# A change to a kernel

A Trainium2 kernel in raw Bass. Each change is traced through the code before it is run; then its result is given, and at the end why.

## The inputs

From the reference program:

~~~python
kernel_name = 'mk_seq_preln_d1_jaxref_r4_d938a2'
_drawn_inputs = setup_inputs
def setup_inputs(seed: int=0):
    np.random.seed(seed)
    _w = jnp.asarray
    def _L0_attn_setup():
        import jax, jax.numpy as jnp
        import numpy as np
        H = 1024
        D = H // 4
        key = jax.random.key(seed)
        k1, k2, k3, k4, k5 = jax.random.split(key, 5)
        x = jax.random.normal(k1, (4, 1024, H), dtype=jnp.float32)
        s_in = 1.0 / np.sqrt(H)
        Wqkv = jax.random.normal(k2, (H, 3 * D), dtype=jnp.float32) * s_in
        bqkv = jax.random.normal(k3, (3 * D,), dtype=jnp.float32) * 0.01
        Wo = jax.random.normal(k4, (D, H), dtype=jnp.float32) * (1.0 / np.sqrt(D))
        bo = jax.random.normal(k5, (H,), dtype=jnp.float32) * 0.01
        return {'x': x, 'Wqkv': Wqkv, 'bqkv': bqkv, 'Wo': Wo, 'bo': bo}
    _L0_attn_in = _L0_attn_setup()
    def _L0_ffn_setup():
        import jax, jax.numpy as jnp
        import numpy as np
        HID, INT, LAT, NE, K = (1024, 2048, 512, 8, 2)
        LN_EPS = 1e-05
        def _layernorm(x, gamma, beta):
            mu = jnp.mean(x, axis=-1, keepdims=True)
            var = jnp.var(x, axis=-1, keepdims=True)
            return (x - mu) * jax.lax.rsqrt(var + LN_EPS) * gamma + beta
        key = jax.random.key(seed)
        ks = jax.random.split(key, 8)
        s = lambda d: 1.0 / np.sqrt(d)
        return {'hidden_states': jax.random.normal(ks[0], (4, 512, HID), jnp.float32), 'gate_w': jax.random.normal(ks[1], (HID, NE), jnp.float32) * s(HID), 'up_w': jax.random.normal(ks[2], (HID, INT), jnp.float32) * s(HID), 'down_w': jax.random.normal(ks[3], (INT, HID), jnp.float32) * s(INT), 'fc1_w': jax.random.normal(ks[4], (HID, LAT), jnp.float32) * s(HID), 'fc2_w': jax.random.normal(ks[5], (LAT, HID), jnp.float32) * s(LAT), 'expert_w': jax.random.normal(ks[6], (LAT, LAT), jnp.float32), 'ln_gamma': jnp.ones((HID,), jnp.float32), 'ln_beta': jnp.zeros((HID,), jnp.float32)}
    _L0_ffn_in = _L0_ffn_setup()
    _d = {'L0_attn_x': _L0_attn_in['x'], 'L0_attn_Wqkv': _L0_attn_in['Wqkv'], 'L0_attn_bqkv': _L0_attn_in['bqkv'], 'L0_attn_Wo': _L0_attn_in['Wo'], 'L0_attn_bo': _L0_attn_in['bo'], 'L0_ffn_gate_w': _L0_ffn_in['gate_w'], 'L0_ffn_up_w': _L0_ffn_in['up_w'], 'L0_ffn_down_w': _L0_ffn_in['down_w'], 'L0_ffn_fc1_w': _L0_ffn_in['fc1_w'], 'L0_ffn_fc2_w': _L0_ffn_in['fc2_w'], 'L0_ffn_expert_w': _L0_ffn_in['expert_w'], 'L0_ffn_ln_gamma': _L0_ffn_in['ln_gamma'], 'L0_ffn_ln_beta': _L0_ffn_in['ln_beta']}
    _x0 = _d['L0_attn_x']
    _d['L0_attn_x'] = jax.random.normal(jax.random.fold_in(jax.random.key(seed), 1), (2, 2048, 1024), dtype=_x0.dtype)
    del _x0
    return _d
def setup_inputs(seed=0):
    import zlib
    import numpy as np
    out = dict(_drawn_inputs(seed))
    spreads = {'L0_ffn_ln_gamma': (1.0, 0.2), 'L0_ffn_ln_beta': (0.0, 0.1)}
    factors = {'L0_attn_bqkv': 4.043, 'L0_attn_bo': 5.323}
    for name, (base, spread) in spreads.items():
        noise = np.random.default_rng([zlib.crc32(name.encode()), seed]).standard_normal(out[name].shape)
        drawn = base * np.exp(spread * noise) if base else spread * noise
        out[name] = jnp.asarray(drawn.astype(out[name].dtype))
    for name, factor in factors.items():
        out[name] = (out[name] * factor).astype(out[name].dtype)
    return out
~~~

## The kernel

This version passes the check below. Parts that the changes do not touch are left out, as marked.

~~~python
import concourse.bass as bass
from concourse import mybir
from contextlib import ExitStack
F32 = mybir.dt.float32
F16 = mybir.dt.float16
U32 = mybir.dt.uint32
ALU = mybir.AluOpType
ACT = mybir.ActivationFunctionType
AX = mybir.AxisListType
RMAX = bass.bass_isa.ReduceOp.max
HI, LO = 0, 1
PRODUCTS = ((HI, HI), (HI, LO), (LO, HI))
P = 128
BANK = 512
# ... lines 15 to 17 left out
QKV_SHIFT = 21
# ... lines 19 to 24 left out
C_BIAS, C_EXP, C_Y, C_SHARED, C_GATE, C_ROUTED, C_SQUARE = range(7)
# ... lines 26 to 30 left out
        self.eng, self.sem = eng, sem
# ... lines 32 to 36 left out
        self.eng, self.sem, self.base, self.n = eng, sem, 0, 0
# ... lines 38 to 42 left out
    def hold(self, held):
        held(self.sem, self.base + self.n)
# ... lines 45 to 49 left out
def first_turn(i):
    return isinstance(i, int) and i == 0
# ... lines 52 to 58 left out
def power_scale(dve, steps, scale, amax):
    bits = scale.bitcast(U32)
    steps.link(dve.tensor_scalar(bits, amax.bitcast(U32), 0x7F800000, None, ALU.bitwise_and))
    steps.link(dve.tensor_scalar(bits, bits, float(97 << 23), float(190 << 23), ALU.max, ALU.min))
    steps.link(dve.tensor_scalar(bits, bits, -1.0, float(268 << 23), ALU.mult, ALU.add))
# ... lines 64 to 66 left out
class Arena:
# ... lines 68 to 70 left out
    def __call__(self, at, shape, dtype):
# ... lines 72 to 75 left out
        assert at % 4 == 0 and at + n * size <= self.SIZE
# ... lines 77 to 82 left out
KB = 1024
AT = dict(
    qkv=0,
    wraw=0,
    wq=96 * KB, hT=120 * KB, x=152 * KB, hn=168 * KB, qk32=176 * KB, v32=184 * KB, raw=188 * KB,
    OT=96 * KB, o32=100 * KB, xr=104 * KB, PT=120 * KB, pp=152 * KB, p32=168 * KB, wo=176 * KB, bo=184 * KB,
    wst=188 * KB, wsp=196 * KB,
    c_hT=0, c_x0=16 * KB, c_hn0=24 * KB, c_hS=0, c_wlat=48 * KB, c_lat=80 * KB, c_hn=88 * KB, c_x=96 * KB, c_acc=104 * KB,
    c_rS=120 * KB, c_p32=168 * KB, c_gamma=176 * KB, c_beta=180 * KB, c_a32=184 * KB, c_r32=188 * KB,
    c_s32=(200 * KB, 184 * KB), c_xres=(28 * KB, 196 * KB),
# ... lines 93 to 100 stand in the diff
def attention_inputs(nc, ctx, dm, dram, keep):
    TOK, S, H, D, TB, TILES = (dm[n] for n in ("TOK", "S", "H", "D", "TB", "TILES"))
    KC = H // P
    NBLK = TOK // TB
    NQK = 2 * D // P
    assert NQK == TILES and H == 2 * BANK and NBLK % 2 == 0 and NBLK >= 4
    place, scales, consts, graw, amall = (keep[n] for n in ("place", "scales", "consts", "graw", "amall"))
    sb = lambda n, s, d: ctx.enter_context(nc.sbuf_tensor("a_" + n, s, d))
    sem = lambda n: ctx.enter_context(nc.semaphore("a_" + n))
# ... lines 110 to 122 left out
    assert len(RAWS) == TILES and 2 * RAW_W * 4 <= Arena.SIZE - AT["raw"]
# ... lines 124 to 126 left out
    x = place(AT["x"], [TILES, H], F32)
    hn = place(AT["hn"], [2, 2, H], F16)
# ... lines 129 to 182 left out
        hold = Holder(sync, held_sp)
# ... lines 184 to 223 left out
    def pool_program(pool):
# ... lines 225 to 236 left out
        pool.tensor_scalar(wq[:, HI, KC - W_POOL:, :], wlast, 1.0, 1.0, ALU.mult, ALU.mult).then_inc(pool_steps, 1)
# ... lines 238 to 247 left out
    def act_program(act):
# ... lines 249 to 256 left out
        def hi_tile(b, u, t):
# ... lines 258 to 262 left out
            nc.scalar.activation(hn[:, t % 2, HI, :], x[:, t, :], ACT.Copy).then_inc(hn_hi, 1)
        def evac_tile(b, t):
# ... lines 265 to 267 left out
            for dst in (qk32[:, t % 2, :], qkv_block(kind, HI, c, b)):
                nc.scalar.activation(dst, bank(BANK_QK + t), ACT.Identity, bias=bcol[:, t:t + 1],
                                     scale=2.0 ** -QKV_SHIFT).then_inc(qk_free, 1)
# ... lines 271 to 305 left out
    def evac_v_block(dve, steps, b):
        dve.wait_ge(v_ready, TILES * b + TILES)
        dve.scalar_tensor_tensor(v32, pV, 2.0 ** -QKV_SHIFT,
                                 brow.rearrange("p (a n) -> p a n", a=1).to_broadcast([P, TILES, D]),
                                 ALU.mult, ALU.add).then_inc(v_free, 1)
        dve.wait_ge(v_free, b + 2)
        rows = v32.rearrange("p t n -> p (t n)")
# ... lines 313 to 326 left out
    def dve_program(dve):
        steps = Steps(dve, dve_steps)
        hold = Holder(dve, held_dve)
# ... lines 330 to 334 left out
        def norm_tile(b, t):
# ... lines 336 to 343 left out
            dve.tensor_scalar(x[:, t, :], x[:, t, :], m[:, 0:1], r, ALU.subtract, ALU.mult).then_inc(normed, 1)
# ... lines 345 to 360 left out
        dve.tensor_scalar(bcol[:], bcol[:], consts[:, C_BIAS:C_BIAS + 1], None, ALU.mult).then_inc(bias_scaled, 1)
        dve.tensor_scalar(brow, brow, consts[:, C_BIAS:C_BIAS + 1], None, ALU.mult).then_inc(bias_scaled, 1)
# ... lines 363 to 365 left out
        for k in range(KC - W_POOL):
            dve.wait_ge(w_hi, k + 1)
            dve.scalar_tensor_tensor(wq[:, LO, k, :], wraw[:, k, :], scales[:, S_QKV:S_QKV + 1],
                                     wq[:, HI, k, :], ALU.mult, ALU.subtract).then_inc(w_split, 1)
# ... lines 370 to 472 left out
def attention(nc, ctx, dm, dram, keep, inputs, mix):
    TOK, S, H, D, NE = (dm[n] for n in ("TOK", "S", "H", "D", "NE"))
    INT, LAT = dm["INT"], dm["LAT"]
    DC, KCH, SB = D // P, S // P, S // BANK
    R = 2 * P
    PAIRS, PER_BATCH = TOK // R, S // R
    HALVES = H // BANK
    KC = H // P
# ... lines 481 to 484 left out
    sem = lambda n: ctx.enter_context(nc.semaphore("b_" + n))
# ... lines 486 to 488 left out
    p32 = place(AT["p32"], [S], F32)
# ... lines 490 to 513 left out
    x1_out = keep["x1_out"]
# ... lines 515 to 546 left out
    def sync_program(sync):
        hold = Holder(sync, held_sp)
        def after_first():
            hold(inputs.v_split, 1)
            sync.dma_start(bo, dram["bo"].rearrange("(a n) -> a n", a=1).to_broadcast([P, H])).then_inc(bo_in, 16)
        for n in range(4):
            sync.sem_inc(x1_out[n], 16)
        def body(g, u, score, pv, out, mid):
            for t in range(2):
# ... lines 556 to 566 left out
                if out:
                    hold(x1_ready, 2 * g + t - 3)
                    sync.dma_start(tile(x1_d, g - 2, t), xr[:, this, :]).then_inc(x1_out[this], 16)
# ... lines 570 to 574 left out
    def pool_program(pool):
        hold = Holder(pool, held_pool)
# ... lines 577 to 579 left out
        def parts_of(s, scale, at, hi, lo, free):
            pool.tensor_scalar(wst[:, s, :], wst[:, s, :], scale, 1.0, ALU.mult, ALU.mult).then_inc(pool_steps, 1)
            hold(pool_steps, at + 1)
            free()
            pool.tensor_scalar(hi, wst[:, s, :], 1.0, 1.0, ALU.mult, ALU.mult).then_inc(pool_steps, 1)
# ... lines 585 to 594 left out
        rows = lambda v: lambda j: v[bass.ds(j, 1)].rearrange("a p n -> (a p) n")
# ... lines 596 to 614 left out
        for count, src, (pattern, sizes), dst, c in jobs:
            scale = scales[:, c:c + 1]
# ... lines 617 to 632 left out
    def act_program(act):
        act.sem_inc(s_free, SB)
        act.sem_inc(o_free, 1)
        def body(g, u, score, pv, out, mid):
# ... lines 637 to 645 left out
            if pv:
                act.wait_ge(pv_ready, g)
                act.wait_ge(o_split, g)
                nc.scalar.activation(o32, pO, ACT.Copy, scale=2.0 ** -PROB_SHIFT).then_inc(o_free, 1)
                act.wait_ge(o_free, g + 1)
                nc.scalar.activation(OT[:, 1 - u, HI, :, :], o32, ACT.Copy).then_inc(o_hi, 1)
        turns(act, body, mid=lambda n, t: mix.act_mid(act, n, t), between=lambda: mix.act_fuse(act))
    def dve_program(dve):
# ... lines 654 to 687 left out
        def body(g, u, score, pv, out, mid):
            for t in range(2):
                if score:
# ... lines 691 to 707 left out
                    dve.tensor_scalar(pp[:, t, HI, :], p32, rp[:], None, ALU.mult).then_inc(p_hi, 1)
                    dve.wait_ge(p_hi, 2 * g + t + 1)
                    dve.scalar_tensor_tensor(pp[:, t, LO, :], p32, rp[:], pp[:, t, HI, :],
                                             ALU.mult, ALU.subtract).then_inc(p_free, 1)
                    assert steps.n == PER_TILE + (SCALE_STEPS if very_first else 0)
                if out:
                    row = xr[:, 2 * u + t, :]
                    dve.wait_ge(x_in[2 * u + t], 16 * (g // 2))
                    for h in range(HALVES):
                        half = xr[:, 2 * u + t, h * BANK:(h + 1) * BANK]
                        dve.wait_ge(y_ready, 4 * g + 2 * t + h - 7)
                        dve.scalar_tensor_tensor(half, bank(BANK_Y + h), consts[:, C_Y:C_Y + 1], half,
                                                 ALU.mult, ALU.add).then_inc(y_free, 1)
# ... lines 721 to 729 left out
        turns(dve, body, mid_first=mid_first, after_first=lambda: inputs.dve_last(dve, steps),
              after_second=lambda: dve.wait_ge(bo_in, 16), before=lambda: mix.dve_before(dve),
# ... lines 732 to 777 left out
def mixture(nc, ctx, dm, dram, keep):
    TOK, S, H, TB, TILES, INT, LAT, NE = (dm[n] for n in ("TOK", "S", "H", "TB", "TILES", "INT", "LAT", "NE"))
    KC, JU, JL, LC = H // P, INT // P, LAT // P, LAT // P
    NBLK, HALVES = TOK // TB, H // BANK
    PAIRS = TOK // (2 * P)
    FUSED = LC * HALVES
    CP, LP = JU // 2, JL // 2
    UP = CP + LP
    HT, HALF = TILES // 2, TB // 2
    RING = len(RING_AT)
# ... lines 788 to 792 left out
    assert HALVES == 2 and TILES == 4 and NE == 8 and JL == 4 and KH * P == BANK
    place, consts, scales, gate, bank, psum = (keep[n] for n in ("place", "consts", "scales", "gate", "bank", "psum"))
    pv_ready, x1_out, gate_split, w_out = (keep[n] for n in ("pv_ready", "x1_out", "gate_split", "w_out"))
    sb = lambda n, s, d: ctx.enter_context(nc.sbuf_tensor("c_" + n, s, d))
    sem = lambda n: ctx.enter_context(nc.semaphore("c_" + n))
# ... lines 798 to 800 left out
    OWN, SUM = 3, 4
    M1, M2, M6, M7, M5, M3, M4 = range(7)
    LEFT = {M1: A11 - 1, M2: A12 - 1, M3: OWN + S4, M4: A22 - 1, M5: OWN + S1, M6: OWN + S2, M7: OWN + S3}
# ... lines 804 to 811 left out
    w2 = [w.rearrange("p (h a n) -> p h a n", h=2, a=2) for w in ring]
    pairs = [place(at, [2, 2, BANK], F32) for at in PAIRS_AT]
    units = [place(at, [2, 2, BANK], F16) for at in UNITS_AT]
    hT = place(AT["c_hT"], [2, KC, TB], F16)
    hS = place(AT["c_hS"], [2, OWN + SUM, KH, HALF], F16)
    rS = place(AT["c_rS"], [CP, 2, OWN + SUM, HALF], F16)
    rP = place(AT["c_rS"], [CP, 2, 4, HALF], F16)
    lat = place(AT["c_lat"], [JL, 2, TB], F16)
    wlat = place(AT["c_wlat"], [LC, 2, H], F16)
    acc = place(AT["c_acc"], [TILES, H], F32)
    r32 = place(AT["c_r32"], [2, 4, HALF], F32)
    p32 = place(AT["c_p32"], [2, 4, HALF], F32)
# ... lines 824 to 826 left out
    c2 = place(AT["c_c2"], [LC, 2, H], F16)
    m32 = place(AT["c_m32"], [2, BANK], F32)
    x0 = place(AT["c_x0"], [2, H], F32)
    hn0 = place(AT["c_hn0"], [2, 2, H], F16)
    x = place(AT["c_x"], [4, BANK], F32)
    hn = place(AT["c_hn"], [2, SUM, BANK], F16)
    xres = [place(at, [H], F32) for at in AT["c_xres"]]
    gamma = place(AT["c_gamma"], [H], F32)
    beta = place(AT["c_beta"], [H], F32)
# ... lines 836 to 850 left out
    cols2, cols1 = slice(0, BANK), slice(BANK, H)
    c11, c12, c21, c22 = (acc[:, second, cols1], acc[:, second, cols2], acc[:, first, cols1], acc[:, first, cols2])
    product_banks = lambda m: psum[:, HT * (m % 4):HT * (m % 4) + HT, :]
    u_bank = lambda p, q: bank(PER_U * (p % 2) + q)
    u_half = lambda p, q: u_bank(p, q).rearrange("p (c n) -> p c n", c=2)
    pG = bank(BANK_G)[:, 0:TILES * 2 * NE].rearrange("p (t e) -> p t e", t=TILES)
    e_in, c2_in, gb_in = sem("e_in"), sem("c2_in"), sem("gb_in")
# ... lines 858 to 864 stand in the diff
    hT_in = [sem(f"hT_in{t}") for t in range(TILES)]
    hS_in = sem("hS_in")
    xres_in = [sem(f"xres_in{s}") for s in range(2)]
# ... lines 868 to 872 left out
    slot_used, u_free, u_two, u_added = sem("slot_used"), sem("u_free"), sem("u_two"), sem("u_added")
    squared, own_hi, own_lo, summed, sum_hi, sum_lo = (sem(n) for n in (
        "squared", "own_hi", "own_lo", "summed", "sum_hi", "sum_lo"))
    lat_split, m1_copied, d_added, rt_ready, rt_added = (sem(n) for n in (
        "lat_split", "m1_copied", "d_added", "rt_ready", "rt_added"))
# ... lines 878 to 885 left out
    PLAIN_TILES = JU + JL
    FIRST_SLOTS = PLAIN_TILES + JU
    FIRST_PAIRS = FIRST_SLOTS // 2
    FIRST_FREED = 2 * JL + JU + 2 * JL
    FREED = UP + LP
    ADDS = 3
    SUMMED = 4 * CP + 2 * SUM
# ... lines 893 to 898 stand in the diff
    d_slot = lambda m, q: U_SLOTS + m * PER_M + q
    used_up_to = lambda i, n: n + 1 if first_turn(i) else SLOTS * i - (SLOTS - FIRST_SLOTS) + n + 1
    copied_up_to = lambda i, p: FIRST_FREED + FREED * (i - 1) + (p + 1 if p <= CP else p + 2)
    use_of = lambda i, n: n if first_turn(i) else FIRST_SLOTS + SLOTS * (i - 1) + n
    slot_of = lambda i, n: use_of(i, n) % RING
    moved_up_to = lambda i, n: 16 * (use_of(i, n) // RING + 1)
# ... lines 905 to 912 left out
    pair_tiles = lambda p: (p, p + CP) if p < CP else (p - CP, p - CP + LP) if p < UP else (p - UP, p - UP + CP)
    lat_tile = lambda n: pair_tiles(n // 2)[n % 2]
    def pair_scale(p):
# ... lines 916 to 922 stand in the diff
            else:
                src, dst = down_rows[j], pairs[s][:, u].rearrange("p h n -> p (h n)")
            sync.dma_start(dst, src).then_inc(pair_in[s], 16)
    def store_own(sync, p):
        to = dram["ws_in"][p] if p < UP else dram["ws_out"][p - UP]
        one, two = 2 * p % RING, (2 * p + 1) % RING
        if p < UP:
            sync.dma_start(to[:, 0:2 * H], ring[one]).then_inc(slot_moved[one], 16)
            sync.dma_start(to[:, 2 * H:3 * H], ring[two][:, H:2 * H]).then_inc(slot_moved[two], 16)
        else:
            sync.dma_start(to[:, 0:H], ring[one][:, H:2 * H]).then_inc(slot_moved[one], 16)
            sync.dma_start(to[:, H:3 * H], ring[two]).then_inc(slot_moved[two], 16)
# ... lines 935 to 967 stand in the diff
        if n < U_SLOTS:
            which = U_LOADS[n % PER_U]
            count = len(range(7)[which])
# ... lines 971 to 976 left out
    def send(sync, hold, b, r):
        at, n, q = OWN * (r % 2), PARTS[r], r // 2
        for a, ready in ((HI, hn_hi), (LO, hn_ready)):
            hold(ready, TILES * b + r + 1)
            sync.dma_start_transpose(
                hS[:, a, at:at + n].rearrange("p s k n -> p (s k) n")[:, :, q * P:(q + 1) * P],
                hn[:, a, 0:n].rearrange("p s n -> p (s n)")).then_inc(hS_in, 16)
# ... lines 984 to 986 left out
    def sync_ahead(sync, n):
        hold = Holder(sync, held_sp)
        if n < TILES:
            for a, ready in ((HI, hn_hi), (LO, hn_ready)):
# ... lines 991 to 994 left out
        if n == TILES:
# ... lines 996 to 1000 left out
            for a in (HI, LO):
                for c in range(LC):
                    sync.dma_start_transpose(eT[:, a, :, c * P:(c + 1) * P], ws_e[c // 2, :, a, c % 2, :]
                                             ).then_inc(e_in, 16)
            for p in range(AT_ONCE // 2):
                load_pair(sync, p)
# ... lines 1007 to 1013 stand in the diff
            store_own(sync, p)
    def sync_program(sync):
        hold = Holder(sync, held_sp)
        for v, n in ((gamma, "ln_gamma"), (beta, "ln_beta")):
            sync.dma_start(v, dram[n].rearrange("(a n) -> a n", a=1).to_broadcast([P, H])).then_inc(gb_in, 16)
# ... lines 1019 to 1026 left out
        def rows(b, q):
# ... lines 1028 to 1030 left out
        def refill(i, n):
            hold(slot_used, used_up_to(i, n))
            if first_turn(i):
                hold(slot_moved[slot_of(i, n)], moved_up_to(i, n))
            ahead, end = n + RING, FIRST_SLOTS if first_turn(i) else SLOTS
            if ahead < end:
                load_slot(sync, i, ahead)
            elif i < NBLK - 1:
                load_slot(sync, i + 1, ahead - end)
        def first_body():
            rows(1, 0)
            for p in range(FIRST_PAIRS):
# ... lines 1043 to 1052 stand in the diff
                if p == 13:
                    send(sync, hold, 1, 1)
                    rows(1, 1)
                if p in (15, 17):
                    send(sync, hold, 1, 2 + (p - 15) // 2)
# ... lines 1058 to 1073 stand in the diff
        def body(i, last):
            if not last:
                hold(hn_ready, TILES * i + TILES)
                rows(i + 1, 0)
            for n in range(SLOTS):
# ... lines 1079 to 1084 stand in the diff
                    if n == U_SLOTS - 1:
                        send(sync, hold, i + 1, 0)
                    if n == 43:
                        send(sync, hold, i + 1, 1)
                        rows(i + 1, 1)
# ... lines 1090 to 1101 left out
    def pool_program(pool):
        def differences(b, q):
            at = SUMMED * (b - 1) + SUM * q
            pool.wait_ge(hn_ready, TILES * b + 2 * q + 1)
            pool.tensor_tensor(x[:, H11], x[:, H12], x[:, H11], ALU.subtract).then_inc(summed, 1)
            pool.tensor_tensor(x[:, H12], x[:, H22], x[:, H12], ALU.subtract).then_inc(summed, 1)
            pool.wait_ge(summed, at + 1)
            pool.tensor_tensor(x[:, H22], x[:, H22], x[:, H11], ALU.subtract).then_inc(summed, 1)
# ... lines 1110 to 1116 stand in the diff
                pool.tensor_tensor(x1, x0, x1, ALU.add).then_inc(pair_summed, 1)
                pool.tensor_tensor(x0, y0, x0, ALU.subtract).then_inc(pair_summed, 1)
                pool.wait_ge(pair_summed, 4 * p + 1)
                pool.tensor_tensor(y0, x1, y0, ALU.subtract).then_inc(pair_summed, 1)
# ... lines 1121 to 1128 left out
                pool.tensor_tensor(x1, x0, x1, ALU.subtract).then_inc(pair_summed, 1)
        def first_body():
            for p in range(FIRST_PAIRS):
                pair_sums(p)
# ... lines 1133 to 1139 stand in the diff
                r, s = r32[:, c % 2], s32[c % 2]
                if half == 0:
                    pool.wait_ge(squared, CP * i + c + 1)
                    pool.wait_ge(sum_lo, CP * (i - 1) + c + 1)
# ... lines 1144 to 1150 left out
            for p in range(UP):
# ... lines 1152 to 1154 left out
                pool.wait_ge(u_free, copied_up_to(i, p))
# ... lines 1156 to 1163 left out
    def sqrt_tile(act, n):
        act.wait_ge(var_ready, n + 1)
        nc.scalar.activation(std[:], mv[:, 1:2], ACT.Sqrt, bias=epsc[:, 0:1], scale=2.0 ** (-2 * FF_SHIFT)
# ... lines 1167 to 1170 left out
    def act_fuse(act):
        act.sem_inc(f_free, 2)
        act.sem_inc(u_free, 2 * JL)
        act.sem_inc(g_free, 1)
        for m in range(FUSED):
            act.wait_ge(f_ready, m + 1)
            act.wait_ge(f_split, m + 1)
            nc.scalar.activation(m32[:, m % 2, :], bank(BANKS_F[m % 2]), ACT.Copy, scale=2.0 ** -FUSE_SHIFT
                                 ).then_inc(f_free, 1)
            if m >= FUSED - AT_ONCE:
                split_hi(act, m - FUSED + AT_ONCE)
    def act_program(act):
        def gate_logits(i):
            act.wait_ge(g_ready, i + 1)
            act.wait_ge(route_ready, i + 1)
            nc.scalar.activation(g16[:], pG, ACT.Copy).then_inc(g_free, 1)
        def part(b, r):
# ... lines 1188 to 1191 left out
            if not (first_turn(b - 1) and r == 0):
                act.wait_ge(hS_in, 32 * (TILES * (b - 1) + r))
            n = PARTS[r]
            nc.scalar.activation(hn[:, HI, 0:n], x[:, 4 - n:], ACT.Copy).then_inc(hn_hi, 1)
        def out_std(i):
            for t in range(TILES):
                act.wait_ge(yvar_ready, TILES * i + t + 1)
                nc.scalar.activation(ystd[:], ymv[:, 1:2], ACT.Sqrt, bias=epsc[:, 1:2],
                                     scale=consts[:, C_SQUARE:C_SQUARE + 1]).then_inc(ystd_ready, 1)
        def first_body():
            gate_logits(0)
            for p in range(FIRST_PAIRS):
                if p < CP:
                    act.wait_ge(own_lo, p + 1)
                for u in range(2):
                    n = 2 * p + u
                    if p < CP:
                        act.wait_ge(slot_used, n + 1)
                        nc.scalar.activation(p32[:, p % 2].rearrange("p (u h) n -> p u (h n)", u=2)[:, u],
                                             bank(BANKS_U[n % 4]), ACT.Relu, scale=2.0 ** -UP_SHIFT).then_inc(u_free, 1)
                    elif p < UP:
                        act.wait_ge(slot_used, n + 1)
                        act.wait_ge(lat_split, n - JU + 1)
                        for dst in (a32[:, n % 2, :], lat[:, lat_tile(n), HI, :]):
                            nc.scalar.activation(dst, bank(BANKS_U[n % 4]), ACT.Copy, scale=2.0 ** -LAT_SHIFT
                                                 ).then_inc(u_free, 1)
                        if u == 0:
                            sqrt_tile(act, TILES + p - CP)
# ... lines 1220 to 1242 stand in the diff
                nc.scalar.activation(rS[:, c, HI, 0:OWN, :], r32[:, c % 2, 4 - OWN:, :], ACT.Copy).then_inc(own_hi, 1)
            def sum_parts(c):
                act.wait_ge(summed, SUMMED * i - 4 * CP + 4 * c + 4)
                nc.scalar.activation(rS[:, c, HI, OWN:, :], s32[c % 2], ACT.Copy).then_inc(sum_hi, 1)
            def copy_first(p):
# ... lines 1248 to 1253 stand in the diff
                shift = UP_SHIFT if p < CP else LAT_SHIFT
                nc.scalar.activation(r32[:, p % 2, 0:2], u_half(p, 0), ACT.Copy, scale=2.0 ** -shift).then_inc(u_free, 1)
            def latent_parts(q):
                act.wait_ge(u_added, ADDS * (UP * (i - 1) + CP + q + 1))
                nc.scalar.activation(lat[:, q::LP, HI, :].rearrange("p u (h n) -> p h u n", h=2),
                                     r32[:, q % 2].rearrange("p (h u) n -> p h u n", u=2), ACT.Copy).then_inc(u_free, 1)
            gate_logits(i)
            for p in range(UP):
                if 1 <= p <= CP:
                    own_parts(p - 1)
                elif p > CP:
# ... lines 1265 to 1277 left out
            nc.scalar.activation(c12, product_banks(M1), ACT.Copy).then_inc(m1_copied, 1)
# ... lines 1279 to 1288 left out
    def norm_stats(dve, steps, wait, rows):
        dve.wait_ge(*wait)
        for h in range(2):
            steps.done(dve.bn_stats(stats[:, h, :], rows[:, h * BANK:(h + 1) * BANK]))
        steps.hold(Holder(dve, held_dve))
        dve.bn_aggr(mv[:], stats[:]).then_inc(var_ready, 1)
    def norm_rows(dve, steps, t):
# ... lines 1296 to 1298 left out
        steps.link(dve.tensor_scalar(x0[:, s, :], x0[:, s, :], mv[:, 0:1], rstd[:], ALU.subtract, ALU.mult))
# ... lines 1300 to 1303 left out
        dve.tensor_tensor(hn0[:, s, LO, :], x0[:, s, :], hn0[:, s, HI, :], ALU.subtract).then_inc(hn_ready, 1)
    def dve_before(dve):
        steps = Steps(dve, dve_steps)
        dve.sem_inc(f_split, 2)
        dve.sem_inc(own_lo, 2)
        dve.sem_inc(sum_lo, 2)
        dve.sem_inc(lat_split, 2)
        dve.sem_inc(rt_added, R_TILES)
# ... lines 1312 to 1314 left out
        assert steps.n == BEFORE
# ... lines 1316 to 1324 left out
    def dve_fuse(dve):
        steps = Steps(dve, dve_steps)
        steps.at(BEFORE + NORM * TILES)
        for m in range(FUSED):
# ... lines 1329 to 1331 left out
            dve.tensor_tensor(wlat[:, c, LO, h], m32[:, m % 2, :], wlat[:, c, HI, h], ALU.subtract).then_inc(f_split, 1)
# ... lines 1333 to 1335 left out
    def dve_route(dve, steps, i):
        hold = Holder(dve, held_dve)
# ... lines 1338 to 1345 left out
        dve.tensor_scalar(route[:], rsum[:], consts[:, C_GATE:C_GATE + 1], consts[:, C_ROUTED:C_ROUTED + 1],
                          ALU.mult, ALU.mult).then_inc(route_ready, 1)
    def dve_program(dve):
        steps = Steps(dve, dve_steps)
        steps.at(BEFORE + NORM * TILES + FUSED)
        for n in range(4):
            dve.wait_ge(x1_out[n], 16 * (PAIRS // 2 + 1))
        dve.sem_inc(out_ready, 2)
        dve.wait_ge(gb_in, 32)
        steps.link(dve.tensor_scalar(gamma, gamma, consts[:, C_SHARED:C_SHARED + 1], None, ALU.mult))
# ... lines 1356 to 1361 left out
        def next_rows(i, s):
            steps.at(start + i * PER_BLOCK + NORM_S * s + (ROUTE if s >= 2 else 0) + 2)
            rows = x[:, 2 * (s % 2):2 * (s % 2) + 2, :]
            dve.wait_ge(std_ready, TILES * (i + 1) + s + 1)
            steps.link(dve.reciprocal(rstd[:], std[:]))
            dve.tensor_scalar(rows, rows, mv[:, 0:1], rstd[:], ALU.subtract, ALU.mult).then_inc(normed, 1)
        def next_part(i, r):
            n = PARTS[r]
            dve.wait_ge(hn_hi, TILES * (i + 1) + r + 1)
            dve.tensor_tensor(hn[:, LO, 0:n], x[:, 4 - n:], hn[:, HI, 0:n], ALU.subtract).then_inc(hn_ready, 1)
        def routing(i, last):
            steps.at(start + i * PER_BLOCK + (0 if last else 2 * NORM_S))
            dve_route(dve, steps, i)
            assert steps.n == ROUTE
        def routed(i, last):
            steps.at(start + i * PER_BLOCK + ROUTE + (0 if last else NORM_S * TILES))
            for t in range(TILES):
                for h in range(HALVES):
                    n = HALVES * t + h
                    part = acc[:, t, h * BANK:(h + 1) * BANK]
                    if first_turn(i):
                        dve.wait_ge(acc_copied, HALVES * D0_LAST.index(t) + h + 1)
                    dve.wait_ge(rt_ready, R_TILES * i + n + 1)
                    dve.scalar_tensor_tensor(part, bank(BANKS_R[n]), route[:, t:t + 1], part, ALU.mult, ALU.add
                                             ).then_inc(rt_added, 1)
                    dve.wait_ge(rt_added, R_TILES * (i + 1) + n + 1)
# ... lines 1388 to 1392 left out
                steps.link(dve.scalar_tensor_tensor(row, row, ymv[:, 0:1], gamma, ALU.subtract, ALU.mult))
                dve.wait_ge(ystd_ready, TILES * i + t + 1)
                steps.link(dve.reciprocal(yrstd[:], ystd[:]))
                steps.link(dve.scalar_tensor_tensor(row, row, yrstd[:], beta, ALU.mult, ALU.add))
                dve.wait_ge(xres_in[t % 2], 16 * (2 * i + t // 2 + 1))
                dve.tensor_tensor(row, row, xres[t % 2], ALU.add).then_inc(out_ready, 1)
            assert steps.n == OUT * TILES
        def first_body():
            for p in range(FIRST_PAIRS):
                for u in range(2):
                    n = 2 * p + u
                    if CP <= p < UP:
                        dve.wait_ge(u_free, 2 * JL + JU + 2 * (n - JU) + 2)
                        dve.tensor_tensor(lat[:, lat_tile(n), LO, :], a32[:, n % 2, :], lat[:, lat_tile(n), HI, :],
                                          ALU.subtract).then_inc(lat_split, 1)
# ... lines 1408 to 1420 stand in the diff
                    next_stats(0, p - CP + 1)
                if p == CP + 1:
                    routing(0, False)
# ... lines 1424 to 1427 left out
                if p == 13:
                    next_stats(0, 2)
                elif p == 14:
# ... lines 1431 to 1436 stand in the diff
                dve.tensor_tensor(rS[:, c, LO, 0:OWN, :], r32[:, c % 2, 4 - OWN:, :], rS[:, c, HI, 0:OWN, :], ALU.subtract
                                  ).then_inc(own_lo, 1)
            def sum_parts(c):
                dve.wait_ge(sum_hi, CP * (i - 1) + c + 1)
                dve.tensor_tensor(rS[:, c, LO, OWN:, :], s32[c % 2], rS[:, c, HI, OWN:, :], ALU.subtract
                                  ).then_inc(sum_lo, 1)
            def latent_parts(q):
                dve.wait_ge(u_free, copied_up_to(i, CP + q) + 1 if q == 0 else FIRST_FREED + FREED * i)
                dve.tensor_tensor(lat[:, q::LP, LO, :].rearrange("p u (h n) -> p h u n", h=2),
                                  r32[:, q % 2].rearrange("p (h u) n -> p h u n", u=2),
                                  lat[:, q::LP, HI, :].rearrange("p u (h n) -> p h u n", h=2), ALU.subtract
                                  ).then_inc(lat_split, 1)
            for p in range(UP):
# ... lines 1450 to 1452 left out
                at = ADDS * (UP * (i - 1) + p)
                if 1 <= p <= CP:
                    own_parts(p - 1)
                elif p > CP:
                    latent_parts(p - CP - 1)
                dve.wait_ge(u_two, UP * (i - 1) + p + 1)
                dve.wait_ge(slot_used, used_up_to(i, PER_U * p + 1))
                dve.scalar_tensor_tensor(r[:, 2:4], u_half(p, 1), 2.0 ** -shift, r[:, 0:2], ALU.mult, ALU.add
# ... lines 1461 to 1463 left out
                dve.scalar_tensor_tensor(r[:, 0:2], u_half(p, 2)[:, 0:1].to_broadcast([P, 2, HALF]), 2.0 ** -shift, odd,
                                         ALU.mult, ALU.add).then_inc(u_added, 1)
# ... lines 1466 to 1469 left out
                dve.scalar_tensor_tensor(ends, u_half(p, 3), 2.0 ** -shift, ends, ALU.mult, ALU.add).then_inc(u_added, 1)
                if p < CP:
                    rows = r.rearrange("p q n -> p (q n)")
                    dve.wait_ge(u_added, at + 3)
                    dve.scalar_tensor_tensor(rows, rows, 0.0, rows, ALU.max, ALU.mult).then_inc(squared, 1)
# ... lines 1475 to 1521 left out
    def pe_gate(pe, i):
# ... lines 1523 to 1527 left out
        else:
            pe.wait_ge(hS_in, 32 * TILES * i)
            pe.wait_ge(rt_added, R_TILES * i + 2)
# ... lines 1531 to 1536 left out
        for t in range(TILES):
            rows = rows_of(t)
# ... lines 1539 to 1542 left out
    def pe_program(pe):
        pe.wait_ge(f_split, 2 + FUSED)
        def routed_tiles(i):
            pe.wait_ge(lat_split, 2 + JL + LP * i)
            for n in range(R_TILES):
# ... lines 1548 to 1552 left out
                products(nc, bank(BANKS_R[n]), lambda a, k: lat[:, k, a, t * P:(t + 1) * P],
                         lambda a, k: wlat[:, k, a, cols], JL).then_inc(rt_ready, 1)
        def first_body():
            for n in range(PLAIN_TILES):
                pe.wait_ge(part_lo, n + 1)
                if n >= 4:
                    pe.wait_ge(u_free, 2 * JL + n - 3)
                products(nc, bank(BANKS_U[n % 4]), lambda a, k: w1[n % RING][:, k // KH, a, k % KH, :],
                         lambda a, k: hT[:, a, k, :], KC).then_inc(slot_used, 1)
            pe.wait_ge(own_lo, CP + 2)
            pe.wait_ge(g_free, 2)
            for j in range(JU):
                pe.wait_ge(part_lo, PLAIN_TILES + j + 1)
                for t in (D0_LAST if j == JU - 1 else (2, 3, 0, 1)):
                    if j == 0 and t == 0:
                        pe.wait_ge(u_free, FIRST_FREED)
# ... lines 1569 to 1578 left out
            pe.wait_ge(bank_done, R_TILES)
# ... lines 1580 to 1582 left out
        def body(i, last):
            def weights(n):
                pe.wait_ge(slot_moved[slot_of(i, n)], moved_up_to(i, n))
            for p in range(UP):
                if p == 0:
                    pe.wait_ge(rt_added, R_TILES * i + 6)
                elif p == 1:
                    pe.wait_ge(rt_added, R_TILES * (i + 1))
                    pe.wait_ge(g_free, i + 2)
                else:
                    pe.wait_ge(u_added, ADDS * (UP * (i - 1) + p - 1))
# ... lines 1594 to 1601 left out
            pe.wait_ge(own_lo, CP * (i + 1) + 2)
            pe.wait_ge(sum_lo, CP * i + 2)
            for m in range(7):
                if m < 4:
                    pe.wait_ge(u_added, ADDS * (UP * (i - 1) + CP + 1 + m // 2))
# ... lines 1607 to 1634 left out
def program(nc, x, Wqkv, bqkv, Wo, bo, gate_w, up_w, down_w, fc1_w, fc2_w, expert_w, ln_gamma, ln_beta, out):
    B, S, H = x.shape
    D, INT, LAT, NE = Wo.shape[0], up_w.shape[1], fc1_w.shape[1], gate_w.shape[1]
    TOK = B * S
    dm = dict(TOK=TOK, S=S, H=H, D=D, INT=INT, LAT=LAT, NE=NE, TB=BANK, TILES=BANK // P)
    dram = dict(
# ... lines 1641 to 1644 left out
        ws_in=nc.dram_tensor("ws_in", [(INT + LAT) // (2 * P), P, 7 * H], F16).ap(),
        ws_out=nc.dram_tensor("ws_out", [INT // (2 * P), P, 7 * H], F16).ap(),
# ... lines 1647 to 1649 left out
    with ExitStack() as ctx:
        sb = lambda n, s, d: ctx.enter_context(nc.sbuf_tensor(n, s, d))
        sem = lambda n: ctx.enter_context(nc.semaphore(n))
        arena = sb("arena", [P, Arena.SIZE // 4], F32)
        place = Arena(arena)
        psum = ctx.enter_context(nc.psum_tensor("psum", [P, 8, BANK], F32))
        keep = dict(
# ... lines 1657 to 1660 left out
            gate_split=sem("gate_split"), x1_out=[sem(f"x1_out{n}") for n in range(4)],
# ... lines 1662 to 1706 left out
~~~

## The check

Each version is built for the chip and then run in the instruction-level simulator with its race detector on. The run must end, and the outputs must be finite and agree with the reference within bounds. A version can fail by a data race, a semaphore race, a deadlock, NaN or inf, wrong values, a read of memory that it has not written, or a refusal by the build. The simulator fills memory that was never written with NaN and refuses most reads of bytes that still belong to an earlier tile.

## Change 1, to the kernel above

~~~diff
--- before.py
+++ after.py
@@ -93,8 +93,8 @@
     c_c2=16 * KB, c_eT=32 * KB, c_m32=40 * KB,
 )
 RING_AT = tuple(n * KB for n in (44, 64, 68, 72, 76, 32, 36, 40))
-PAIRS_AT = tuple(n * KB for n in (188, 196, 152, 160))
-UNITS_AT = tuple(n * KB for n in (104, 108, 112, 116))
+PAIRS_AT = tuple(n * KB for n in (188, 196, 152, 160, 168))
+UNITS_AT = tuple(n * KB for n in (104, 108, 112, 116, 28, 184, 80, 84, 88, 92))
 BANK_QK, BANK_V = 0, 4
 BANK_S, BANK_O, BANK_Y = 0, 4, 5
 BANKS_F, BANKS_U, BANK_G, BANKS_R = (7, 0), (0, 1, 2, 3), 7, (6, 7, 0, 1, 2, 3, 4, 5)
@@ -858,7 +858,7 @@
     pair_in = [sem(f"pair_in{s}") for s in range(len(PAIRS_AT))]
     part_hi, part_lo, pair_summed, unit_hi, unit_lo = (sem(n) for n in (
         "part_hi", "part_lo", "pair_summed", "unit_hi", "unit_lo"))
-    unit_out = [sem(f"unit_out{s}") for s in range(len(UNITS_AT))]
+    unit_out = [sem(f"unit_out{s}") for s in range(4)]
     bank_done, acc_copied = sem("bank_done"), sem("acc_copied")
     slot_moved = [sem(f"slot_moved{s}") for s in range(RING)]
     x_in = [sem(f"x_in{s}") for s in range(2)]
@@ -893,6 +893,15 @@
     ADDED = 7
     R_TILES = TILES * HALVES
     AT_ONCE = 4
+    LATE_PAIRS = 2
+    IN_TIME = FIRST_PAIRS - LATE_PAIRS
+    STAGE_OF = [0, 1, 2, 3] * 3 + [4, 0, 1, 2, 3, 4]
+    UNIT_OF = [0, 1, 2, 3] * (UP // 2) + [4, 5] * (IN_TIME - UP) + [6, 7, 8, 9]
+    assert len(STAGE_OF) == FIRST_PAIRS and len(UNIT_OF) == 2 * FIRST_PAIRS
+    earlier = lambda table, n: [k for k in range(n) if table[k] == table[n]]
+    stage = lambda p: pairs[STAGE_OF[p]]
+    UNIT_SEMS = 4
+    units_out = lambda s, n: 16 * len(range(s, n, UNIT_SEMS))
     ORDER = (0, 2, 1, 3)
     D0_LAST = (3, 0, 1, 2)
     PARTS = (OWN, SUM, OWN, SUM)
@@ -916,7 +925,7 @@
         c = S_UP if p < CP else S_FC1 if p < UP else S_DOWN
         return scales[:, c:c + 1]
     def load_pair(sync, p):
-        s = p % len(PAIRS_AT)
+        s = STAGE_OF[p]
         for u, j in enumerate(pair_tiles(p)):
             if p < UP:
                 src, dst = (up_cols if p < CP else fc1_cols)[j], pairs[s][:, u].rearrange("p h (k n) -> p (h k) n", n=P)
@@ -935,33 +944,33 @@
     def store_units(sync, p):
         to = dram["ws_in"][p] if p < UP else dram["ws_out"][p - UP]
         for v in range(2):
-            s = (2 * p + v) % len(UNITS_AT)
-            sync.dma_start(to[:, (OWN + 2 * v) * H:(OWN + 2 * v + 2) * H], units[s].rearrange("p h a n -> p (h a n)")
-                           ).then_inc(unit_out[s], 16)
+            k = 2 * p + v
+            sync.dma_start(to[:, (OWN + 2 * v) * H:(OWN + 2 * v + 2) * H], units[UNIT_OF[k]].rearrange("p h a n -> p (h a n)")
+                           ).then_inc(unit_out[k % UNIT_SEMS], 16)
     def split_hi(act, n):
         p = n // 2
-        act.wait_ge(pair_in[p % len(PAIRS_AT)], 32 * (p // len(PAIRS_AT) + 1))
+        act.wait_ge(pair_in[STAGE_OF[p]], 32 * (len(earlier(STAGE_OF, p)) + 1))
         if n >= RING:
             act.wait_ge(slot_used, n - RING + 1)
             act.wait_ge(slot_moved[n % RING], 16 * (n // RING))
-        nc.scalar.activation(w2[n % RING][:, :, HI, :], pairs[p % len(PAIRS_AT)][:, n % 2], ACT.Copy, scale=pair_scale(p)
+        nc.scalar.activation(w2[n % RING][:, :, HI, :], stage(p)[:, n % 2], ACT.Copy, scale=pair_scale(p)
                              ).then_inc(part_hi, 1)
     def split_lo(dve, n):
         p, w = n // 2, w2[n % RING]
         dve.wait_ge(part_hi, n + 1)
-        dve.scalar_tensor_tensor(w[:, :, LO, :], pairs[p % len(PAIRS_AT)][:, n % 2], pair_scale(p), w[:, :, HI, :],
+        dve.scalar_tensor_tensor(w[:, :, LO, :], stage(p)[:, n % 2], pair_scale(p), w[:, :, HI, :],
                                  ALU.mult, ALU.subtract).then_inc(part_lo, 1)
     def split_unit_hi(act, k):
-        p, s = k // 2, k % len(UNITS_AT)
+        p = k // 2
         act.wait_ge(pair_summed, 4 * p + 4)
-        if k >= len(UNITS_AT):
-            act.wait_ge(unit_out[s], 16 * (k // len(UNITS_AT)))
-        nc.scalar.activation(units[s][:, :, HI, :], pairs[p % len(PAIRS_AT)][:, k % 2], ACT.Copy, scale=pair_scale(p)
+        for n in earlier(UNIT_OF, k)[-1:]:
+            act.wait_ge(unit_out[n % UNIT_SEMS], units_out(n % UNIT_SEMS, n + 1))
+        nc.scalar.activation(units[UNIT_OF[k]][:, :, HI, :], stage(p)[:, k % 2], ACT.Copy, scale=pair_scale(p)
                              ).then_inc(unit_hi, 1)
     def split_unit_lo(dve, k):
-        p, w = k // 2, units[k % len(UNITS_AT)]
+        p, w = k // 2, units[UNIT_OF[k]]
         dve.wait_ge(unit_hi, k + 1)
-        dve.scalar_tensor_tensor(w[:, :, LO, :], pairs[p % len(PAIRS_AT)][:, k % 2], pair_scale(p), w[:, :, HI, :],
+        dve.scalar_tensor_tensor(w[:, :, LO, :], stage(p)[:, k % 2], pair_scale(p), w[:, :, HI, :],
                                  ALU.mult, ALU.subtract).then_inc(unit_lo, 1)
     def load_slot(sync, i, n):
         s = slot_of(i, n)
@@ -1007,7 +1016,7 @@
     def sync_end(sync):
         hold = Holder(sync, held_sp)
         hold(pv_ready, PAIRS)
-        for p in range(AT_ONCE // 2, len(PAIRS_AT)):
+        for p in range(AT_ONCE // 2, 4):
             load_pair(sync, p)
         for p in range(AT_ONCE // 2):
             hold(part_lo, 2 * p + 2)
@@ -1043,10 +1052,16 @@
                 if p + AT_ONCE // 2 < FIRST_PAIRS:
                     hold(part_lo, 2 * p + AT_ONCE + 2)
                     store_own(sync, p + AT_ONCE // 2)
-                hold(unit_lo, 2 * p + 2)
-                store_units(sync, p)
-                if p + len(PAIRS_AT) < FIRST_PAIRS:
-                    load_pair(sync, p + len(PAIRS_AT))
+                if p < IN_TIME:
+                    hold(unit_lo, 2 * p + 2)
+                    store_units(sync, p)
+                for n in range(4, FIRST_PAIRS):
+                    before = earlier(STAGE_OF, n)[-1:]
+                    if before == [p]:
+                        load_pair(sync, n)
+                    elif not before and p == CP:
+                        hold(own_lo, CP + 2)
+                        load_pair(sync, n)
                 if p == UP:
                     hold(slot_used, PLAIN_TILES)
                     send(sync, hold, 1, 0)
@@ -1058,16 +1073,17 @@
                 if p == 15:
                     for s in range(RING):
                         hold(slot_moved[s], 16 * JU // RING)
-                    for s in range(len(UNITS_AT)):
-                        hold(unit_out[s], 16 * JU // len(UNITS_AT))
+                    for s in range(UNIT_SEMS):
+                        hold(unit_out[s], units_out(s, JU))
                 if p >= 15:
                     for u in range(2):
                         refill(0, FIRST_SLOTS - RING + 2 * (p - 15) + u)
             for u in range(2):
                 refill(0, FIRST_SLOTS - 2 + u)
+            for s in range(UNIT_SEMS):
+                hold(unit_out[s], units_out(s, 2 * IN_TIME))
+            for u in range(2):
                 residual(0, u)
-            for s in range(len(UNITS_AT)):
-                hold(unit_out[s], 16 * 2 * FIRST_PAIRS // len(UNITS_AT))
             for t in range(2):
                 residual(0, 2 + t)
                 store(0, t)
@@ -1079,6 +1095,13 @@
                 refill(i, n)
                 if n in (1, 3):
                     store(i - 1, 2 + n // 2)
+                if first_turn(i - 1) and n == 5:
+                    for p in range(IN_TIME, FIRST_PAIRS):
+                        hold(unit_lo, 2 * p + 2)
+                        store_units(sync, p)
+                if first_turn(i - 1) and n == 30:
+                    for s in range(UNIT_SEMS):
+                        hold(unit_out[s], units_out(s, 2 * FIRST_PAIRS))
                 if n in (44, 46):
                     residual(i, (n - 44) // 2)
                 if not last:
@@ -1110,7 +1133,7 @@
             pool.wait_ge(summed, at + 3)
             pool.tensor_tensor(x[:, H21], x[:, H21], x[:, H22], ALU.subtract).then_inc(summed, 1)
         def pair_sums(p):
-            w = pairs[p % len(PAIRS_AT)]
+            w = stage(p)
             y0, y1, x0, x1 = (w[:, u, h] for u in range(2) for h in range(2))
             pool.wait_ge(part_lo, 2 * p + 2)
             if p < UP:
@@ -1133,7 +1156,9 @@
                 if p == 14:
                     differences(1, 0)
             differences(1, 1)
-            pool.wait_ge(unit_lo, 2 * FIRST_PAIRS)
+            pool.wait_ge(unit_lo, 2 * IN_TIME)
+            for s in range(UNIT_SEMS):
+                pool.wait_ge(unit_out[s], units_out(s, 2 * IN_TIME))
         def body(i, last):
             at = SUMMED * i - 4 * CP
             def sums_of(c, half):
@@ -1220,23 +1245,30 @@
                     if n + AT_ONCE < FIRST_SLOTS:
                         split_hi(act, n + AT_ONCE)
                 if p < CP:
+                    act.wait_ge(u_free, 2 * JL + 2 * p + 2)
+                    nc.scalar.activation(p32[:, p % 2], p32[:, p % 2], ACT.Square).then_inc(squared, 1)
                     act.wait_ge(squared, p + 1)
                     nc.scalar.activation(rP[:, p, HI], p32[:, p % 2], ACT.Copy).then_inc(own_hi, 1)
-                for u in range(2):
-                    split_unit_hi(act, 2 * p + u)
+                if p < IN_TIME:
+                    for u in range(2):
+                        split_unit_hi(act, 2 * p + u)
                 if p in (10, 13, 15, 17):
                     part(1, (10, 13, 15, 17).index(p))
                 if p in (13, 14):
                     sqrt_tile(act, TILES + 2 + p - 13)
-            act.wait_ge(unit_lo, 2 * FIRST_PAIRS)
-            for s in range(len(UNITS_AT)):
-                act.wait_ge(unit_out[s], 16 * 2 * FIRST_PAIRS // len(UNITS_AT))
+            act.wait_ge(unit_lo, 2 * IN_TIME)
+            for s in range(UNIT_SEMS):
+                act.wait_ge(unit_out[s], units_out(s, JU + JL))
             for n in range(R_TILES):
                 t, h = D0_LAST[n // HALVES], n % HALVES
                 act.wait_ge(bank_done, n + 1)
                 nc.scalar.activation(acc[:, t, h * BANK:(h + 1) * BANK], bank(HALVES * t + h), ACT.Copy
                                      ).then_inc(acc_copied, 1)
             out_std(0)
+            act.wait_ge(rt_ready, R_TILES)
+            act.wait_ge(hS_in, 32 * TILES)
+            for k in range(2 * IN_TIME, 2 * FIRST_PAIRS):
+                split_unit_hi(act, k)
         def body(i, last):
             def own_parts(c):
                 act.wait_ge(squared, CP * i + c + 1)
@@ -1248,6 +1280,9 @@
                 if p < 2:
                     act.wait_ge(lat_split, 2 + JL + LP * (i - 1) - 1 + p)
                 else:
+                    if p == CP:
+                        for s in range(UNIT_SEMS):
+                            act.wait_ge(unit_out[s], units_out(s, 2 * FIRST_PAIRS))
                     act.wait_ge(own_lo, CP * i + p - 1)
                     act.wait_ge(summed, SUMMED * i - 4 * CP + 4 * (p - 2) + 4)
                 act.wait_ge(slot_used, used_up_to(i, PER_U * p))
@@ -1408,13 +1443,11 @@
                     if n + AT_ONCE < FIRST_SLOTS:
                         split_lo(dve, n + AT_ONCE)
                 if p < CP:
-                    rows = p32[:, p % 2].rearrange("p q n -> p (q n)")
-                    dve.wait_ge(u_free, 2 * JL + 2 * p + 2)
-                    dve.tensor_tensor(rows, rows, rows, ALU.mult).then_inc(squared, 1)
                     dve.wait_ge(own_hi, p + 1)
                     dve.tensor_tensor(rP[:, p, LO], p32[:, p % 2], rP[:, p, HI], ALU.subtract).then_inc(own_lo, 1)
-                for u in range(2):
-                    split_unit_lo(dve, 2 * p + u)
+                if p < IN_TIME:
+                    for u in range(2):
+                        split_unit_lo(dve, 2 * p + u)
                 if p in (CP, CP + 1):
                     next_rows(0, p - CP)
                 if p in (CP - 1, CP):
@@ -1431,6 +1464,8 @@
                     next_rows(0, 2)
                     next_stats(0, 3)
             routed(0, False)
+            for k in range(2 * IN_TIME, 2 * FIRST_PAIRS):
+                split_unit_lo(dve, k)
         def body(i, last):
             def own_parts(c):
                 dve.wait_ge(own_hi, CP * i + c + 1)
~~~

### Trace

1. Hunks in order.
- PAIRS_AT gains 168 KB; UNITS_AT gains 28, 184, 80, 84, 88 and 92 KB.
- `unit_out` stays at four semaphores, now chosen by `k % 4`.
- New tables STAGE_OF, UNIT_OF and IN_TIME.
- `load_pair`, `store_units` and the split helpers use the tables.
- `sync_end` still loads pairs 2 and 3.
- The first-body sync loop stores units only for `p < IN_TIME` and loads by table.
- Residual and body holds move; late stores land at n == 5 and a hold at n == 30.
- Pool uses `stage(p)` and new end waits.
- ScalarE takes over the square of p32 and gets late unit splits; its body gets a wait at `p == CP`.
- VectorE loses the square and gets late LO splits.

2. Constants: JU = 16, JL = 4, CP = 8, LP = 2, UP = 10, PLAIN_TILES = 20, FIRST_SLOTS = 36, FIRST_PAIRS = 18, IN_TIME = 16. STAGE_OF has 12 + 6 = 18 entries; UNIT_OF has 20 + 12 + 4 = 36. Both asserts hold. Pair 12 uses stage 4, 13 to 17 use 0, 1, 2, 3, 4. Units k = 20..31 alternate slots 4 and 5 (28 KB, 184 KB); 32..35 use 80 to 92 KB.

3. Does stage 4 collide with c_p32 at 168 KB, both 8 KB? Pair 12 has no predecessor and is loaded at sync p = 8 after `hold(own_lo, CP + 2)` = 10. `own_lo` starts at 2, so all eight LO subtractions that read p32 are finished. ScalarE's reads precede them through `own_hi`. The load is ordered.

4. Square on ScalarE: it waits `u_free` 2·JL + 2p + 2, squares in place, waits `squared` p + 1, then copies to rP. VectorE reads after `own_hi`. The next write of that p32 half waits `own_lo` p + 1, offset by 2. The removed VectorE wait on `u_free` is covered by `own_hi`.

5. Do two stores in flight share one `unit_out` semaphore harmfully? k = 22 reuses slot 4 of k = 20 and waits `unit_out[0]` ≥ units_out(0, 21) = 96, which is all of 0, 4, 8, 12, 16, 20. k = 24, the next on that semaphore, can be stored only after its split, and ScalarE reaches that split past k = 22's wait. The full total is therefore demanded before a further increment can exist. The same holds for the other residues; the Trainium skill's DMA page warns of early engine completions from a later DMA, and that is excluded here.

6. Late units 32..35 at 80 to 96 KB overlie lat (8 KB at 80) and hn (8 KB at 88). ScalarE waits `rt_ready` 8, so the matmul reads of lat are done, and `hS_in` 128, so the transposes of hn are done. Stores leave at n == 5; `copy_first(CP)` waits all of `unit_out` before the printed latent writes. Exactly where `part(2, r)` runs in the later body is left out.

7. Do block 1's rS writes hit pairs 16 and 17 (160 to 176 KB) before their LO splits? rS is 56 KB from 120 KB, so columns from about c = 5 reach them. `own_parts(c)` waits `squared` CP·i + c + 1, which VectorE raises in the body after its late `split_unit_lo` calls. ScalarE's own reads are covered by the same wait, since each `split_unit_lo` first waits for `unit_hi`, which ScalarE's reads raise. VectorE is strict FIFO by the Trainium skill's PSUM page, so these accesses are ordered.

8. Deadlock around n == 5: `unit_lo` 34 needs ScalarE's late splits, which need `rt_ready` 8 and `hS_in` 128. Both come from first-body work: PE's routed tiles and sends made by sync up to p = 17. Sync's body refills at n < 4 wait on PE slots that need nothing of ScalarE behind the late splits; at n = 4 PE also waits `g_free` 3, which ScalarE raises after them. No printed cycle.

9. Slot 4 at 28 KB lies on the tail of hn0 (24 to 32 KB) and on xres[0]. hn0 serves block 0's rows before the first body; `residual(0, 0)` now follows units_out(s, 32). Slot 5's later owner s32[1] at 184 KB is written by Pool after its wait for units_out(s, 32).

10. Slot 5's earlier owner is `c_a32` = 184 KB. a32 is indexed `a32[:, n % 2, :]`, BANK fp32 values each, so n even uses 184 to 186 KB and n odd 186 to 188 KB. ScalarE writes it for n = 16..19; VectorE reads it in `lat[..., LO, :] = a32 - lat HI`, incrementing `lat_split`. Unit 21 writes 184 to 188 KB at p = 10. Is VectorE's read for n = 18 and 19 finished by then?

ScalarE's only waits on `lat_split` in the first body are `n - JU + 1`: for n = 19 that is 4, and with the initial 2 it covers only n = 16 and 17. So the answer must come from later waits on ScalarE.

11. ScalarE's waits after copying n = 19:
- `split_hi(22)`, `(23)`: pair_in[3] for pair 11, issued after `unit_lo` 16; `slot_used` 16.
- `split_unit_hi(18)`, `(19)`: `pair_summed` 40 and unit_out for k = 14 and 15, again `unit_lo` 16.
- `split_hi(24)`, `(25)`: pair_in[4], issued at sync p = 8 after `part_lo` 22, `unit_lo` 18 and `own_lo` 10; slot_moved from `store_own(8)`; `slot_used` 18.
- `split_unit_hi(20)`, `(21)`: `pair_summed` 44; no earlier user of slots 4 and 5, so no unit_out wait.
- `part(1, 0)` comes after these splits.

12. How far do these push VectorE? Its order is, per n, the lat subtraction and then `split_lo(n + 4)`. `part_lo` 22 is `split_lo(21)`, issued at n = 17. `unit_lo` 18 is `split_unit_lo(17)`, still in iteration p = 8. `sqrt_tile(5)` needs var_ready 6, from `next_stats(0, 1)`, also p = 8. Pool's `pair_sums(10)` prints `part_lo` 22; a few of its arithmetic lines are left out. The reads for n = 18 and 19 belong to p = 9, after every one of these events. PE's `slot_used` 20 depends on `part_lo` 20 only.

So nothing printed orders VectorE's a32 reads at n = 18 and 19 before ScalarE's write of unit 21. Before the change, units stayed in 104 to 120 KB and never met a32.

13. Weighing: the stage, semaphore and late-unit paths are ordered by printed lines. The one open pair is ScalarE's HI write into units[5] against VectorE's latent reads of a32. The write trails by several instructions, so values may well survive, but the waits do not establish the order. A data race is the expected first failure; the residual doubt lies in Pool's unprinted lines.

Verdict before the run: it fails with a data race (chance of passing: 30 in 100).

### Result

The version failed with a data race.

~~~text
RaceCondition: Single-core race (core 0)
WRITE(arena) without proper synchronization with prior op READ(arena) that updates x1_out2 to 144, but this WRITE only waited on x1_out2 >= 128. The prior op is SDMA packets on HWDGE queue of SP (qSPDynamicHW) engines 0,1,2,3,4,5,6,7,8,9,10,11,12,13,14,15 (#276 on engine 0).
Prior Instruction I-730 :  SP DMACopy out=[dt.float32@x1_set+3932160:[[1024, 128], [1, 1024]]] in=[dt.float32@arena_set+28672:[[52224, 128], [1, 1024]]] queue=qSPDynamicHW mode=Copy oob_is_err=True cce_op=AluOpType.bypass single_packet=False ant_dge_precooked=True  update:S[x1_out2]+=16
Current Instruction I-4188 : ACT Activation wait:S[c_pair_summed]>=8 out=[dt.float16@arena_set+57344:[[104448, 128], [1024, 2], [1, 512]]] in=[dt.float32@arena_set+50176:[[52224, 128], [1, 1024]], 0, dt.float32@scales_set+2:[[8, 128], [1, 1]], 0] func=ActivationFunctionType.Copy  update:S[c_unit_hi]++1
~~~

## Trying a fix

ScalarE's `split_unit_hi(2)` writes 112 KB (57344 fp16 elements) while attention's DMA from `xr[:, 2, :]` may be reading it. That store raises `x1_out2` to 144 = 16 * (PAIRS // 2 + 1); ScalarE is known to have waited only for 128. VectorE waits for 144 before its first body. Formerly it raised `squared`, so ScalarE inherited that wait before unit splits. Moving the square to ScalarE left a wait on its own increment; `pair_summed` 8 needs only `part_lo` 4, reached in the fusion. Repair: restore a VectorE-produced wait; `part_lo` 2p + 6 ends the `split_lo` calls that preceded each old square, replacing that order for every p below CP. Likewise unit 21 lacks step 10's a32 order: `lat_split` 2 + JL supplies it.

~~~diff
--- before.py
+++ after.py
@@ -1249,6 +1249,9 @@
                     nc.scalar.activation(p32[:, p % 2], p32[:, p % 2], ACT.Square).then_inc(squared, 1)
                     act.wait_ge(squared, p + 1)
+                    act.wait_ge(part_lo, 2 * p + AT_ONCE + 2)
                     nc.scalar.activation(rP[:, p, HI], p32[:, p % 2], ACT.Copy).then_inc(own_hi, 1)
                 if p < IN_TIME:
+                    if p == UP:
+                        act.wait_ge(lat_split, 2 + JL)
                     for u in range(2):
                         split_unit_hi(act, 2 * p + u)
~~~

`part_lo` 6 comes after VectorE's four `x1_out` waits, so every unit split follows the stores from `xr`; `lat_split` 6 follows all four reads of a32. ScalarE has already issued the `split_hi` calls and latent copies that those VectorE instructions need, so no cycle appears. Remaining risks are the late units against `part(2, r)`, whose place is left out, and the end waits on `unit_out` for JU + JL, which later stores have passed. Passing is likelier than not. Chance of passing: 72 in 100.

The patched version passed the check.

The pass confirms that the two waits leave no reported race; the patched version was not run on a chip. The first wait cures the fault but orders more than needed: p == 0 suffices for `xr`, and later turns hold ScalarE to VectorE's splits. The `lat_split` wait was not tested alone. "reached in the fusion" is likely, as lines 1333 to 1335 are left out.

## Why change 1 failed

An engine that overwrites bytes which a DMA reads must be ordered after that DMA's reads: its own wait for that DMA's full increment does it, or a wait on an increment that itself comes after such a wait. Before the change, `squared` passed VectorE's wait on the stores to ScalarE. `own_lo` 1 and 2 did not pass that wait on, being met by `dve.sem_inc(own_lo, 2)` in `dve_before`, which VectorE issues ahead of its waits on `x1_out`. On a chip the write could overwrite x1 rows still being read: the Trainium skill's DMA page says only the full increment shows that the data has landed (not run).

The trace in hindsight. The race was forecast for a cause other than the reported one: steps 10 to 12 decided it on a32 against `units[5]`, while the message names `units[2]` and the `xr` store. Step 13's "The one open pair" is false, since 112 KB was open too. Its "ordered by printed lines" goes too far for the late units, as step 6 leaves the place of `part(2, r)` open. Step 4 checked only the removed `u_free` wait and overlooked what the VectorE-raised `squared` carried.

Step 11's "ScalarE's waits after copying n = 19" wrongly lists `split_hi(22)`, which follows n = 18 and so precedes those copies. Step 12's "depends on `part_lo` 20 only" leaves out PE's wait for `u_free` 24; ScalarE raises that count, so it adds no order after VectorE's reads. The a32 finding stands on the printed lines, with Pool lines left out as steps 12 and 13 say. No run shows it; the patched version closes it with `act.wait_ge(lat_split, 2 + JL)`.

To carry over. When work moves to another engine, ask what its semaphore told the old waiter: a wait on an increment by VectorE also carried VectorE's earlier DMA waits, and a self-raised one does not.
